# Prologue and first-batch schedule: the fused value-output weight products, their two halves split around the first head's scores on TensorE, ScalarE and VectorE

A Trainium2 kernel in raw Bass, reviewed for correctness before it was run.

## The reference

~~~python
import numpy as np
import jax
import jax.numpy as jnp
def _softmax(x, axis=-1):
    return jax.nn.softmax(x, axis=axis)
def _gelu(x):
    return jax.nn.gelu(x, approximate=True)
def _silu(x):
    return jax.nn.silu(x)
def _sigmoid(x):
    return jax.nn.sigmoid(x)
def _layernorm(x, axis=-1, eps=1e-05):
    m = jnp.mean(x, axis=axis, keepdims=True)
    v = jnp.var(x, axis=axis, keepdims=True)
    return (x - m) / jnp.sqrt(v + eps)
def _scatter_add(tgt, idx, src, axis=0):
    return tgt.at[idx].add(src)
def _segment_sum(src, seg, n):
    return jax.ops.segment_sum(src, seg, n)
kernel_name = 'mk_seq_preln_d1_jaxref_r8_8da034'
def setup_inputs(seed: int=0):
    np.random.seed(seed)
    _w = jnp.asarray
    def _L0_attn_setup():
        import jax, jax.numpy as jnp
        import numpy as np
        import math
        NUM_HEADS = 8
        EMB = 128
        HEAD_DIM = 128
        B, T = (1, 512)
        def sinusoidal_pe(T, d, dtype=jnp.float32):
            pos = jnp.arange(T, dtype=dtype)[:, None]
            inv_freq = jnp.exp(-math.log(10000.0) * jnp.arange(0, d, 2, dtype=dtype) / d)
            ang = pos * inv_freq[None, :]
            pe = jnp.zeros((T, d), dtype=dtype)
            pe = pe.at[:, 0::2].set(jnp.sin(ang))
            pe = pe.at[:, 1::2].set(jnp.cos(ang))
            return pe
        key = jax.random.key(seed)
        ks = jax.random.split(key, 6)
        s = lambda fan_in: 1.0 / math.sqrt(fan_in)
        x = jax.random.normal(ks[0], (B, T, EMB), dtype=jnp.float32)
        Wq = jax.random.normal(ks[1], (EMB, NUM_HEADS * HEAD_DIM), dtype=jnp.float32) * s(EMB)
        bq = jax.random.normal(ks[2], (NUM_HEADS * HEAD_DIM,), dtype=jnp.float32) * s(EMB)
        Wkv = jax.random.normal(ks[3], (EMB, 2 * HEAD_DIM), dtype=jnp.float32) * s(EMB)
        bkv = jax.random.normal(ks[4], (2 * HEAD_DIM,), dtype=jnp.float32) * s(EMB)
        Wo = jax.random.normal(ks[5], (NUM_HEADS * HEAD_DIM, EMB), dtype=jnp.float32) * s(NUM_HEADS * HEAD_DIM)
        return {'x': x, 'Wq': Wq, 'bq': bq, 'Wkv': Wkv, 'bkv': bkv, 'Wo': Wo}
    _L0_attn_in = _L0_attn_setup()
    def _L0_ffn_setup():
        import jax, jax.numpy as jnp
        import numpy as np
        NUM_EXPERTS_TOTAL = 9
        TOP_K = 2
        key = jax.random.key(seed)
        k0, k1, k2, k3, k4 = jax.random.split(key, 5)
        B, S, H, I = (2, 256, 128, 352)
        E = NUM_EXPERTS_TOTAL
        x = jax.random.normal(k0, (B, S, H), dtype=jnp.float32)
        Wr = jax.random.normal(k1, (H, E), dtype=jnp.float32) * 0.02
        Wg = jax.random.normal(k2, (E, H, I), dtype=jnp.float32) * 0.02
        Wu = jax.random.normal(k3, (E, H, I), dtype=jnp.float32) * 0.02
        Wd = jax.random.normal(k4, (E, I, H), dtype=jnp.float32) * 0.02
        return {'x': x, 'Wr': Wr, 'Wg': Wg, 'Wu': Wu, 'Wd': Wd}
    _L0_ffn_in = _L0_ffn_setup()
    _d = {'L0_attn_x': _L0_attn_in['x'], 'L0_attn_Wq': _L0_attn_in['Wq'], 'L0_attn_bq': _L0_attn_in['bq'], 'L0_attn_Wkv': _L0_attn_in['Wkv'], 'L0_attn_bkv': _L0_attn_in['bkv'], 'L0_attn_Wo': _L0_attn_in['Wo'], 'L0_ffn_Wr': _L0_ffn_in['Wr'], 'L0_ffn_Wg': _L0_ffn_in['Wg'], 'L0_ffn_Wu': _L0_ffn_in['Wu'], 'L0_ffn_Wd': _L0_ffn_in['Wd']}
    _x0 = _d['L0_attn_x']
    _d['L0_attn_x'] = jax.random.normal(jax.random.fold_in(jax.random.key(seed), 1), (8, 512, 128), dtype=_x0.dtype)
    del _x0
    return _d
def reference(L0_attn_x, L0_attn_Wq, L0_attn_bq, L0_attn_Wkv, L0_attn_bkv, L0_attn_Wo, L0_ffn_Wr, L0_ffn_Wg, L0_ffn_Wu, L0_ffn_Wd):
    def _L0_attn_ref(x, Wq, bq, Wkv, bkv, Wo):
        import jax, jax.numpy as jnp
        import numpy as np
        import math
        NUM_HEADS = 8
        EMB = 128
        HEAD_DIM = 128
        B, T = (1, 512)
        def sinusoidal_pe(T, d, dtype=jnp.float32):
            pos = jnp.arange(T, dtype=dtype)[:, None]
            inv_freq = jnp.exp(-math.log(10000.0) * jnp.arange(0, d, 2, dtype=dtype) / d)
            ang = pos * inv_freq[None, :]
            pe = jnp.zeros((T, d), dtype=dtype)
            pe = pe.at[:, 0::2].set(jnp.sin(ang))
            pe = pe.at[:, 1::2].set(jnp.cos(ang))
            return pe
        Bsz, Tlen, E = x.shape
        q = (x @ Wq + bq).reshape(Bsz, Tlen, NUM_HEADS, HEAD_DIM)
        kv = x @ Wkv + bkv
        k, v = (kv[..., :HEAD_DIM], kv[..., HEAD_DIM:])
        q = jnp.transpose(q, (0, 2, 1, 3))
        pe = sinusoidal_pe(Tlen, HEAD_DIM, x.dtype)
        q = q + pe[None, None, :, :]
        k = k + pe[None, :, :]
        scale = 1.0 / math.sqrt(HEAD_DIM)
        scores = jnp.einsum('bhqd,bkd->bhqk', q, k) * scale
        causal = jnp.tril(jnp.ones((Tlen, Tlen), dtype=bool))
        scores = jnp.where(causal[None, None, :, :], scores, jnp.finfo(scores.dtype).min)
        probs = jax.nn.softmax(scores, axis=-1)
        attn = jnp.einsum('bhqk,bkd->bhqd', probs, v)
        out = jnp.transpose(attn, (0, 2, 1, 3)).reshape(Bsz, Tlen, NUM_HEADS * HEAD_DIM)
        return out @ Wo
    def _L0_ffn_ref(x, Wr, Wg, Wu, Wd):
        import jax, jax.numpy as jnp
        import numpy as np
        NUM_EXPERTS_TOTAL = 9
        TOP_K = 2
        B, S, H = x.shape
        E = NUM_EXPERTS_TOTAL
        T = B * S
        logits = jnp.einsum('bsh,he->bse', x, Wr)
        probs = jax.nn.softmax(logits, axis=-1)
        topk_w, topk_idx = jax.lax.top_k(probs, TOP_K)
        topk_w = topk_w / jnp.sum(topk_w, axis=-1, keepdims=True)
        xf = x.reshape(T, H)
        wf = topk_w.reshape(T, TOP_K)
        idxf = topk_idx.reshape(T, TOP_K)
        cw = jnp.zeros((T, E), dtype=x.dtype).at[jnp.arange(T)[:, None], idxf].add(wf)
        gate = jax.nn.silu(jnp.einsum('th,ehi->tei', xf, Wg))
        hidden = gate * jnp.einsum('th,ehi->tei', xf, Wu)
        out = jnp.einsum('tei,eih,te->th', hidden, Wd, cw)
        return out.reshape(B, S, H)
    x = L0_attn_x
    x = x + _L0_attn_ref(_layernorm(x, axis=-1), L0_attn_Wq, L0_attn_bq, L0_attn_Wkv, L0_attn_bkv, L0_attn_Wo)
    x = x + _L0_ffn_ref(_layernorm(x, axis=-1), L0_ffn_Wr, L0_ffn_Wg, L0_ffn_Wu, L0_ffn_Wd)
    return x
_drawn_inputs = setup_inputs
def setup_inputs(seed=0):
    import zlib
    import numpy as np
    out = dict(_drawn_inputs(seed))
    spreads = {}
    factors = {'L0_attn_bq': 2.984,
     'L0_ffn_Wr': 8.0,
     'L0_ffn_Wg': 8.0,
     'L0_ffn_Wu': 8.0,
     'L0_ffn_Wd': 8.0}
    for name, (base, spread) in spreads.items():
        noise = np.random.default_rng([zlib.crc32(name.encode()), seed]).standard_normal(out[name].shape)
        drawn = base * np.exp(spread * noise) if base else spread * noise
        out[name] = jnp.asarray(drawn.astype(out[name].dtype))
    for name, factor in factors.items():
        out[name] = (out[name] * factor).astype(out[name].dtype)
    return out
~~~

## The kernel before

This version passed the check below.

Parts that the change does not touch are left out, as marked.

~~~python
from contextlib import ExitStack
import numpy as np
import concourse.bass as bass
from concourse import mybir
F32, F32R = mybir.dt.float32, mybir.dt.float32r
BF16, I32 = mybir.dt.bfloat16, mybir.dt.int32
ALU = mybir.AluOpType
ACT = mybir.ActivationFunctionType
AX = mybir.AxisListType
B, T, D = 8, 512, 128
H = 8
QT = T // 128
NTOK = B * T
NT = NTOK // 128
E, I, TOPK = 9, 352, 2
IC = 3
IP = IC * 128
SCALE = float(D) ** -0.5
EPS = 1e-5
NEG = -1.0e30
BIG = 3.0e38
ROW = D + 2
CAP = NTOK + 128
NX = 8
TILES = -(-(TOPK * NTOK // 128 + E - 1) // NX) * NX
SPARE = TILES - TOPK * NTOK // 128
PADS = E + SPARE
XS_ROWS = E * CAP + SPARE * 128
Y_ROWS = TOPK * NTOK + PADS * 128
SCATTERS = QT * TOPK
GROUPS = TILES // NX
FULL = -(-(TOPK * (B - 2) * T - E * 127) // 128)
EARLY = 3 * NX
assert EARLY <= FULL
PR = [128 * (qt * (qt + 1) // 2) for qt in range(QT + 1)]
VW_ORDER = [(0, 0), (1, 0), (0, 1), (1, 1), (2, 0), (3, 0), (2, 1), (3, 1)]
STEPS = 2 * H + 2 * 2 + 1 + (5 * TOPK + 1) + 4
C_ID = 0
C_MASK = C_ID + 128
C_LT = C_MASK + T
C_REV = C_LT + 128
C_THR = C_REV + QT * E
C_LE = C_THR + NT
C_J = C_LE + E * E
C_CAP = C_J + TILES
C_END = C_CAP + E
def constants():
# ... lines 48 to 52 left out
    c[:, C_REV:C_REV + QT * E] = np.tile(E - np.arange(E), QT)
# ... lines 54 to 68 left out
def block_kernel(nc, x, wq, bq, wkv, bkv, wo, wr, wg, wu, wd, consts, dest, positions, out):
    ctx = ExitStack()
    with ctx:
        def sb(name, shape, dt=F32):
            return ctx.enter_context(nc.sbuf_tensor(name, shape, dt))
        def sem(name):
            return ctx.enter_context(nc.semaphore(name))
        xs_dram = nc.dram_tensor("xs_dram", (XS_ROWS, ROW), F32, kind="Internal").ap()
        y_dram = nc.dram_tensor("y_dram", (Y_ROWS, D), F32, kind="Internal").ap()
# ... lines 78 to 167 left out
        bank = [ctx.enter_context(nc.psum_tensor(f"bank{i}", [128, 512], F32)) for i in range(8)]
        s_bank = [bank[0][:, 0:128], bank[0][:, 128:384], bank[1][:, 0:384], bank[2][:, 0:512]]
        t_bank = [bank[3], bank[4]]
        o_bank = bank[5]
        a_bank, b_bank = bank[6], bank[7]
        def r_bank(b):
            return bank[1] if isinstance(b, int) and b == B - 1 else b_bank
        ld_x0 = sem("ld_x0"); ld_x = sem("ld_x"); ld_kv = sem("ld_kv"); ld_q = sem("ld_q"); ld_o = sem("ld_o"); pool_pow = sem("pool_pow"); pool_e2 = sem("pool_e2"); pe_wvT = sem("pe_wvT"); act_wvT = sem("act_wvT"); pe_wvo = sem("pe_wvo"); pe_bvo = sem("pe_bvo"); pool_wsum = sem("pool_wsum"); ld_moe = sem("ld_moe")
        cast_done = sem("cast_done"); pad_ready = sem("pad_ready"); pad_out = sem("pad_out"); pad_zero = sem("pad_zero")
        dve_step = sem("dve_step")
        act_whi = sem("act_whi"); dve_wlo = sem("dve_wlo"); ld_gu = [sem("ld_gu0"), sem("ld_gu1")]
        pool_gu = sem("pool_gu"); act_qh = sem("act_qh"); pool_ql = sem("pool_ql"); act_kh = sem("act_kh")
        dve_kl = sem("dve_kl"); pool_step = sem("pool_step"); dve_xl = sem("dve_xl"); m_xTl = sem("m_xTl")
# ... lines 181 to 199 left out
        LD_KV, LD_Q, LD_O = 16 * 4, 16 * 2, 16 * 3
        LD_MOE = 16 * IC
# ... lines 202 to 205 left out
        def _(sp):
            xv = x.rearrange("b (t p) d -> p (b t) d", p=128)
            xs3 = x_all[:, :].rearrange("p (t d) -> p t d", d=D)
            sp.dma_start(xs3[:, 0:QT, :], xv[:, 0:QT, :]).then_inc(ld_x0, 16)
            for dst, src in ((cst[:, :], consts), (wkv_in, wkv), (bkv_sb[:, :], bkv), (pe_sb[:, :], positions)):
                sp.dma_start(dst, src).then_inc(ld_kv, 16)
            for dst, src in ((wq_in, wq), (bq_sb[:, :], bq)):
                sp.dma_start(dst, src).then_inc(ld_q, 16)
            for dst, src in ((wo_in.rearrange("p (h n) -> p h n", n=D), wo.rearrange("(h p) n -> p h n", p=D)),
                             (wr_sb[:, :], wr), (dst0[:, :], dest)):
                sp.dma_start(dst, src).then_inc(ld_o, 16)
# ... lines 217 to 237 left out
            def load_tile(g, i, row):
                if not (isinstance(g, int) and g == 0):
                    sp.wait_ge(y_out[i], g * 16)
                sp.dma_start(xs[:, i, :], xs_dram[bass.ds(row, 128), :]).then_inc(xs_in[i], 16)
# ... lines 242 to 275 left out
        def _(pool):
# ... lines 277 to 280 left out
            def dispatch(b, n, m):
                if n == 0:
                    pool.wait_ge(dve_slot, b + 1)
                    if not isinstance(b, int):
                        passed(pool)
                for i in range(n, m):
# ... lines 287 to 293 left out
            def query_rest(b, h):
                pool.wait_ge(act_qh, 8 * b + h + 1)
                pool.tensor_tensor(qT[1][:, h % 2, :], qT_in[:, h % 2, :], qT[0][:, h % 2, :].bitcast(F32),
                                   ALU.subtract).then_inc(pool_ql, 1)
            def split_expert(e):
                pool.wait_ge(ld_gu[e % 2], 32 * (e // 2 + 1))
                pool.tensor_copy(wgu_sb[0][:, e, :], wgu_in[:, e % 2, :]).then_inc(pool_step, 1)
                pool.wait_ge(pool_step, e + 1)
                pool.tensor_tensor(wgu_sb[1][:, e, :], wgu_in[:, e % 2, :],
                                   wgu_sb[0][:, e, :].bitcast(F32), ALU.subtract).then_inc(pool_gu, 1)
            def body(b, last):
                dispatch(b - 2, 0, SCATTERS // 2)
# ... lines 306 to 326 left out
            pool.wait_ge(ld_o, LD_O)
            n, halves = H * D // 2, wo_in
            for i in range(3):
                if i > 0:
                    pool.wait_ge(pool_wsum, i)
                pool.tensor_tensor(wo_sum[:, 0:n], halves[:, 0:n], halves[:, n:2 * n], ALU.add).then_inc(pool_wsum, 1)
                n, halves = n // 2, wo_sum
            query_rest(0, 0)
            query_rest(0, 1)
# ... lines 336 to 350 left out
            with pool.Fori(2, B - 1) as b:
                body(b, False)
            body(B - 1, True)
            dispatch(B - 2, 0, SCATTERS)
            release(B - 2)
            rstds(B - 1, 1)
            def results(g, i):
                pool.wait_ge(m_ys, g * NX + i + 1)
                if not isinstance(g, int):
                    passed(pool)
                pool.indirect_dma_start(
# ... lines 362 to 376 left out
        def _(pe):
            def pairs(out, w, x, start=True, stop=True):
                pe.matmul(out, w[0], x[0], start=start, stop=False)
                pe.matmul(out, w[0], x[1], start=False, stop=False)
                return pe.matmul(out, w[1], x[0], start=False, stop=stop)
            def cols(pair, a, b):
                return [t[:, a:b] for t in pair]
            def project_x(b, first):
                pe.wait_ge(dve_xn, b + 1)
                if not first:
                    pe.wait_ge(dve_lg, b - 1)
                for t in range(QT):
                    last = pe.transpose(b_bank[:, t * 128:(t + 1) * 128], xn[:, t, :], ident)
                last.then_inc(pe_xnT, 1)
            def project_k(b):
                pe.wait_ge(dve_xl, b + 1)
                if not isinstance(b, int) or b > 0:
                    pe.wait_ge(dve_q, 8 * b)
                pairs(a_bank[:, :], cols(wk_sb, 0, D), cols(xnT, 0, T)).then_inc(pe_k, 1)
            def values(b):
                for n, (kt, i) in enumerate(VW_ORDER):
                    if kt > 1:
                        pe.wait_ge((act_vw, dve_vw)[i], 4 * b + kt - 1)
                    elif (kt, i) == (0, 1):
                        pe.wait_ge(dve_q, 8 * b + 3)
                    out_bank = (t_bank, (a_bank, b_bank))[i][kt % 2]
                    pairs(out_bank[:, :], cols(xnT, kt * 128, (kt + 1) * 128),
                          cols(wvo_sb, i * 512, (i + 1) * 512)).then_inc(pe_vw, 1)
            def queries(b, h):
                if h == 0:
                    pe.wait_ge(dve_kT, b + 1)
                elif h == 3:
                    pe.wait_ge(dve_vw, 4 * b + 3)
                else:
                    pe.wait_ge(dve_q, 8 * b + h)
                pairs(a_bank[:, :], cols(wq_sb, h * D, (h + 1) * D), cols(xnT, 0, T)).then_inc(pe_q, 1)
            def scores(b, h, qt, odd):
                w = (qt + 1) * 128
                if qt == 0:
                    pe.wait_ge(dve_q, 8 * b + h + 1)
                    ins = pe.matmul(s_bank[0], qT_in[:, h % 2, 0:128], kT_in[:, odd, 0:w], start=True, stop=True)
                else:
                    if qt == 1:
# ... lines 420 to 425 left out
            def transposes(b, h, qt):
# ... lines 427 to 431 left out
                pe.wait_ge(dve_pn, n + 1)
                for kt in range(qt + 1):
                    last = pe.transpose(t_bank[qt % 2][:, kt * 128:(kt + 1) * 128],
                                        pr[:, h % 2, PR[qt] + kt * 128:PR[qt] + (kt + 1) * 128], ident)
                last.then_inc(pe_t, 1)
            def attend(b, h, first):
# ... lines 438 to 442 left out
                q3 = (QT - 1) * 128
                for kt in range(QT - 1):
                    pe.matmul(o_bank[:, kt * 128:q3], vw[:, kt, h * D:(h + 1) * D],
                              pT[:, h % 2, kt, kt * 128:q3], start=(h == 0 and kt == 0),
                              stop=False)
                pe.wait_ge(act_pT, 32 * b + 4 * h + 4)
                for kt in range(QT):
                    last = pe.matmul(o_bank[:, q3:], vw[:, kt, h * D:(h + 1) * D],
                                     pT[:, h % 2, kt, q3:], start=False,
                                     stop=(h == H - 1 and kt == QT - 1))
                last.then_inc(pe_av, 1)
            def residual(b, in_body):
# ... lines 455 to 465 left out
            def logits(b):
                pe.wait_ge(act_xn2T, b + 1)
                for t in range(QT):
                    last = pe.matmul(r_bank(b)[:, t * E:(t + 1) * E], xn2T[:, t * 128:(t + 1) * 128], wr_sb[:, :],
                                     start=True, stop=True)
                last.then_inc(pe_lg, 1)
            def ranks(b, in_body):
                if in_body:
                    pe.wait_ge(dve_xl, b + 3)
                pe.wait_ge(dve_oh, b + 1)
                w = QT * E
                rb = r_bank(b)
                pe.matmul(rb[:, 64:64 + w], lt_bf[:, :], oh_bf[:, :], start=True, stop=False)
                for t in range(1, QT):
                    pe.matmul(rb[:, 64 + t * E:64 + w], one_bf[:, :], oh_bf[:, 0:w - t * E],
                              start=False, stop=(t == QT - 1))
                for t in range(QT):
                    last = pe.matmul(rb[:, 128:128 + E], one_bf[:, :], oh_bf[:, t * E:(t + 1) * E],
                                     start=(t == 0), stop=(t == QT - 1))
                last.then_inc(pe_cnt, 1)
            def body(b, first, last, odd):
                for s in range(H):
                    prev = (b, s - 1) if s else (b - 1, H - 1)
                    behind = s > 0 or not first
                    if 0 < s < H - 2:
                        queries(b, s + 2)
                    if behind:
                        transposes(*prev, 0)
                        transposes(*prev, 1)
                    scores(b, s, 0, odd)
                    scores(b, s, 1, odd)
                    if behind:
                        transposes(*prev, 2)
                    scores(b, s, 2, odd)
                    if behind:
                        transposes(*prev, 3)
                    scores(b, s, 3, odd)
                    if not first and s == 4:
                        logits(b - 1)
                    if not first and s == (H - 2 if last else H - 1):
                        ranks(b - 1, not last)
                    if not last:
                        if s == H - 3:
                            project_x(b + 1, first)
                        if s == H - 2:
                            project_k(b + 1)
                    if behind:
                        attend(*prev, first or s == 0)
                    if s == 0:
                        queries(b, 2)
                        if first:
                            pe.wait_ge(dve_wlo, 4)
                        values(b)
                    if not first and s == 1:
                        residual(b - 1, True)
                    if not first and s == 3:
                        normed(b - 1)
                    if s >= H - 2 and not last:
                        queries(b + 1, s - (H - 2))
            pe.wait_ge(ld_kv, LD_KV)
            project_x(0, True)
            pe.transpose(o_bank[:, 0:D], wkv_in[:, D:2 * D], ident).then_inc(pe_wvT, 1)
            pe.wait_ge(dve_wlo, 1)
            project_k(0)
            pe.wait_ge(dve_wlo, 2)
            queries(0, 0)
            pe.wait_ge(act_wvT, 1)
            pe.wait_ge(ld_o, LD_O)
            pe.matmul(t_bank[0][:, :], wvT, wo_in[:, 0:512], start=True, stop=True).then_inc(pe_wvo, 1)
            queries(0, 1)
            pe.matmul(t_bank[1][:, :], wvT, wo_in[:, 512:1024], start=True, stop=True).then_inc(pe_wvo, 1)
            pe.wait_ge(pool_wsum, 3)
            pe.matmul(o_bank[:, 0:1], wo_sum[:, 0:D], bkv_sb[:, 1:2], start=True, stop=True).then_inc(pe_bvo, 1)
            body(0, True, False, 0)
            with pe.Fori(1, B - 2, 2) as b:
                body(b, False, False, 1)
                body(b + 1, False, False, 0)
            body(B - 1, False, True, 1)
            for qt in range(QT):
                transposes(B - 1, H - 1, qt)
            def flat(w):
                return w[:, :, :].rearrange("p e n -> p (e n)")
            wgu_flat = [flat(w) for w in wgu_sb]
            wd_flat = wd_sb[:, :, :, :].rearrange("p e c n -> p (e c n)")
            def experts(j, n):
                return nc.values_load_multi_w_load_instructions(
                    e_tab[0:1, bass.ds(j, n)], engines=(mybir.EngineType.PE,), min_val=0, max_val=E - 1,
                    skip_runtime_bounds_check_because="VectorE clamps them to the experts")[1]
            def m_transpose(g, i):
                pe.wait_ge(xs_in[i], g * 16 + 16)
                if not (isinstance(g, int) and g * NX + i == 0):
                    pe.wait_ge(m_xTl, g * NX + i)
                pe.transpose(bank[0][:, 0:D], xs[:, i, 0:D], ident).then_inc(m_xT, 1)
# ... lines 559 to 564 left out
            def m_hidden_t(g, i):
                j = g * NX + i
                pe.wait_ge(m_hid, j + 1)
                if not (isinstance(g, int) and j < 1):
                    pe.wait_ge(m_hTc, j)
                for c in range(IC):
# ... lines 571 to 573 left out
            def m_down(g, i, e, last_tile=False):
                j = g * NX + i
                if last_tile:
                    pe.wait_ge(m_hTc, j + 1)
                if not (isinstance(g, int) and j < 1):
                    pe.wait_ge(m_ys, j)
                for c in range(IC):
# ... lines 581 to 586 left out
            def expert_group(g, first, last):
                for i in range(NX):
# ... lines 589 to 597 left out
                    if first and i == 1:
                        pe.wait_ge(act_oT, B)
                    m_product(g, i, e[i], True)
                    if not (first and i < 2):
                        m_down(*tile(g, i - 2), old[i] if i < 2 else e[i - 2])
                    if isinstance(g, int):
                        if (g, i) == (0, 0):
                            residual(B - 1, False)
# ... lines 606 to 615 left out
            attend(B - 1, H - 1, False)
            expert_group(0, True, False)
            expert_group(1, False, False)
            pe.wait_ge(dve_tab, 3)
            with pe.Fori(2, GROUPS - 1) as g:
                expert_group(g, False, False)
            expert_group(GROUPS - 1, False, True)
            old = experts(TILES - 2, 2)
            m_hidden_t(GROUPS - 1, NX - 1)
            m_down(GROUPS - 1, NX - 2, old[0])
            m_down(GROUPS - 1, NX - 1, old[1], last_tile=True)
        @block.scalar
        def _(act):
            def project_x(b):
                act.wait_ge(pe_xnT, b + 1)
                act.copy(xnT[0][:, :], b_bank[:, :]).then_inc(act_xnT, 1)
            def project_k(b, odd):
                act.wait_ge(dve_kT, b + 1)
                act.copy(kT[0][:, odd, :], kT_in[:, odd, :]).then_inc(act_kh, 1)
            def values(b, kt):
                act.wait_ge(pe_vw, 8 * b + VW_ORDER.index((kt, 0)) + 1)
                act.copy(vw[:, kt, 0:512], t_bank[kt % 2][:, :]).then_inc(act_vw, 1)
            def output(b):
                act.wait_ge(pe_av, 8 * b + 8)
                act.activation(oT[:, :], o_bank[:, :], ACT.Identity, bias=bvo[:, 0:1]).then_inc(act_oT, 1)
            def queries(b, h):
                act.wait_ge(dve_q, 8 * b + h + 1)
                act.copy(qT[0][:, h % 2, :], qT_in[:, h % 2, :]).then_inc(act_qh, 1)
            def exps(b, h, qt):
                act.wait_ge(dve_negs, 32 * b + 4 * h + qt + 1)
                p = pr[:, h % 2, PR[qt]:PR[qt + 1]]
                act.activation(p, p, ACT.Exp,
                               bias=nmax[:, h % 2, qt:qt + 1], scale=-1.0,
                               accum_out=rsum[:, h % 2, qt:qt + 1]).then_inc(act_p, 1)
            def evacuate(b, h, qt, first):
                act.wait_ge(pe_t, 32 * b + 4 * h + qt + 1)
                if qt == 0 and not (first and h < 2):
                    act.wait_ge(pe_av, 8 * b + h - 1)
                act.copy(pT[:, h % 2, 0:qt + 1, qt * 128:(qt + 1) * 128],
                         t_bank[qt % 2][:, 0:(qt + 1) * 128].rearrange("p (k q) -> p k q", q=128)).then_inc(act_pT, 1)
            def normed(b):
                act.wait_ge(pe_xn2T, b + 1)
                act.copy(xn2T[:, :], r_bank(b)[:, :]).then_inc(act_xn2T, 1)
            def ratio(b):
                act.wait_ge(dve_gap, b + 1)
                act.activation(e2[:, :], gap[:, :], ACT.Exp).then_inc(act_e2, 1)
            def body(b, first, last, odd):
                for s in range(H):
                    prev = (b, s - 1) if s else (b - 1, H - 1)
                    behind = s > 0 or not first
                    if behind:
                        evacuate(*prev, 0, first)
                        evacuate(*prev, 1, first)
                    if 0 < s < H - 1:
                        queries(b, s + 1)
                    if s == 4 and not first:
                        normed(b - 1)
                    if behind:
                        evacuate(*prev, 2, first)
                    exps(b, s, 0)
                    exps(b, s, 1)
                    if behind:
                        evacuate(*prev, 3, first)
                    exps(b, s, 2)
                    exps(b, s, 3)
                    if s == 0:
                        queries(b, 1)
                    elif s == H - 1 and not last:
                        queries(b + 1, 0)
                    if s == 6 and not first:
                        ratio(b - 1)
                    if not last:
                        if s == H - 3:
                            project_x(b + 1)
                        if s == H - 2:
                            project_k(b + 1, 1 - odd)
                    if s == 0:
                        if not first:
                            output(b - 1)
                        for kt in range(QT):
                            values(b, kt)
            act.wait_ge(ld_kv, LD_KV)
            act.copy(wk_sb[0][:, :], wkv_in[:, 0:D]).then_inc(act_whi, 1)
            project_x(0)
            act.wait_ge(pe_wvT, 1)
            act.copy(wvT, o_bank[:, 0:D]).then_inc(act_wvT, 1)
            act.wait_ge(ld_q, LD_Q)
            act.copy(wq_sb[0][:, :], wq_in).then_inc(act_whi, 1)
            project_k(0, 0)
            queries(0, 0)
            for i in range(2):
                act.wait_ge(pe_wvo, i + 1)
                act.copy(wvo_sb[0][:, i * 512:(i + 1) * 512], t_bank[i][:, :]).then_inc(act_whi, 1)
            act.wait_ge(pe_bvo, 1)
            act.copy(bvo[:, :], o_bank[:, 0:1])
            body(0, True, False, 0)
            with act.Fori(1, B - 2, 2) as b:
                body(b, False, False, 1)
                body(b + 1, False, False, 0)
            body(B - 1, False, True, 1)
            for qt in range(QT):
                evacuate(B - 1, H - 1, qt, False)
            act.preload_act_table(ACT.Silu)
            def m_rows(g, i):
                j = g * NX + i
                act.wait_ge(m_xT, j + 1)
                act.copy(xsT[0][:, i % 2, :], bank[0][:, 0:D]).then_inc(m_xTc, 1)
            def m_silu(g, i):
                j = g * NX + i
                act.wait_ge(m_g, j + 1)
# ... lines 726 to 733 left out
            def expert_group(g, first, last):
                for i in range(NX):
# ... lines 736 to 738 left out
                    if not (first and i < 2):
                        m_result(*tile(g, i - 2))
                    if isinstance(g, int):
                        if (g, i) == (0, 4):
                            normed(B - 1)
            m_rows(0, 0)
            output(B - 1)
            expert_group(0, True, False)
            expert_group(1, False, False)
            with act.Fori(2, GROUPS - 1) as g:
                expert_group(g, False, False)
            expert_group(GROUPS - 1, False, True)
            m_result(GROUPS - 1, NX - 2)
            m_result(GROUPS - 1, NX - 1)
        @block.vector
        def _(dve):
# ... lines 755 to 761 left out
            def moments(b, which, st_, mv_):
                if not isinstance(b, int):
                    passed(dve)
                for t in range(QT):
                    ins = dve.bn_stats(st_[:, t, :], x_tile(b, t))
                link(ins)
                if not isinstance(b, int):
                    passed(dve)
                for t in range(QT):
# ... lines 771 to 773 left out
            def norm_in(b):
                if not isinstance(b, int) or b > 0:
                    dve.wait_ge(pe_xnT, b)
                dve.wait_ge(pool_rstd[0], b + 1)
                for t in range(QT):
                    ins = dve.tensor_scalar(xn[:, t, :], x_tile(b, t), mv[:, t, 0:1], rstd[:, 0, t:t + 1],
                                            ALU.subtract, ALU.mult)
                ins.then_inc(dve_xn, 1)
            def x_rest(b):
                dve.wait_ge(act_xnT, b + 1)
                dve.tensor_tensor(xnT[1][:, :], b_bank[:, :], xnT[0][:, :].bitcast(F32),
                                  ALU.subtract).then_inc(dve_xl, 1)
            def keys(b, odd):
                dve.wait_ge(pe_k, b + 1)
                dve.scalar_tensor_tensor(out=kT_in[:, odd, :], in0=a_bank[:, :], scalar=bkv_sb[:, 0:1],
                                         in1=pe_sb[:, :], op0=ALU.add, op1=ALU.add).then_inc(dve_kT, 1)
            def key_rest(b, odd):
                dve.wait_ge(act_kh, b + 1)
                dve.tensor_tensor(kT[1][:, odd, :], kT_in[:, odd, :], kT[0][:, odd, :].bitcast(F32),
                                  ALU.subtract).then_inc(dve_kl, 1)
            def values(b, kt):
                dve.wait_ge(pe_vw, 8 * b + VW_ORDER.index((kt, 1)) + 1)
                dve.tensor_copy(vw[:, kt, 512:1024], (a_bank, b_bank)[kt % 2][:, :]).then_inc(dve_vw, 1)
            def queries(b, h):
                dve.wait_ge(pe_q, 8 * b + h + 1)
                dve.scalar_tensor_tensor(out=qT_in[:, h % 2, :], in0=a_bank[:, :], scalar=bq_sb[:, h:h + 1],
                                         in1=pe_sb[:, :], op0=ALU.add, op1=ALU.add).then_inc(dve_q, 1)
            def masked(b, h, qt):
                n = 32 * b + 4 * h + qt
                dve.wait_ge(pe_s, n + (2 if qt == 0 else 1))
                w = (qt + 1) * 128
                if not isinstance(b, int):
                    passed(dve)
                dve.tensor_tensor_reduce(out=pr[:, h % 2, PR[qt]:PR[qt + 1]], in0=s_bank[qt],
# ... lines 808 to 830 left out
            def norm_mid(b):
                dve.wait_ge(rows_free, b + 1)
                dve.wait_ge(pool_rstd[1], b + 1)
                for t in range(QT):
                    dve.tensor_scalar(payload[:, t, :, 0:D],
                                      x_tile(b, t).rearrange("p (o d) -> p o d", o=1).broadcast_to((128, TOPK, D)),
                                      mv2[:, t, 0:1], rstd[:, 1, t:t + 1], ALU.subtract, ALU.mult)
                d = payload[:, :, :, D].bitcast(I32)
                dve.tensor_scalar(d, d, T, None, ALU.add).then_inc(dve_x2n, 1)
# ... lines 840 to 843 left out
            def choose(b, k):
# ... lines 845 to 856 left out
                else:
                    dve.tensor_tensor(oh_bf[:, :], oh[:, 0, :], oh[:, 1, :], ALU.add).then_inc(dve_oh, 1)
                    dve.tensor_tensor(gap[:, :], top[:, 1, :], top[:, 0, :], ALU.subtract).then_inc(dve_gap, 1)
            def place(b):
                if isinstance(b, int) and b == B - 1:
                    dve.wait_ge(pool_e2, 1)
                else:
# ... lines 864 to 883 left out
            def expert_tiles(early):
                link(dve.tensor_tensor(cnt[:, :], fill[:, :], cst[:, C_CAP:C_CAP + E], ALU.subtract))
                if early:
                    link(dve.tensor_scalar(cnt[:, :], cnt[:, :], -127.0, None, ALU.add))
# ... lines 888 to 890 left out
                if not early:
                    link(dve.tensor_tensor(ntile[:, :], ntile[:, :], taken[:, 0:E], ALU.subtract))
                link(dve.tensor_tensor(cumm[:, :].rearrange("p (e f) -> p e f", f=E),
                                       cst[:, C_LE:C_LE + E * E].rearrange("p (e f) -> p e f", f=E),
# ... lines 895 to 900 left out
            def tile_rows(early, n):
# ... lines 902 to 905 left out
                link(dve.reduce_sum(st[:, 0:n], k3, AX.X))
                link(dve.tensor_tensor(st[:, 0:n], cst[:, C_J:C_J + n], st[:, 0:n], ALU.subtract))
                if early:
                    link(dve.tensor_scalar(st[:, 0:n], st[:, 0:n], 128.0, None, ALU.mult))
                else:
                    link(dve.tensor_scalar(st[:, 0:n], st[:, 0:n], taken[:, 0:1], 128.0, ALU.add, ALU.mult))
                link(dve.scalar_tensor_tensor(out=rowf[:, 0:n], in0=ej[:, 0:n], scalar=float(CAP), in1=st[:, 0:n],
                                              op0=ALU.mult, op1=ALU.add))
                dve.tensor_copy(row_tab[:, at:at + n], rowf[:, 0:n])
                dve.tensor_scalar(e_tab[:, at:at + n], ej[:, 0:n], float(E - 1), None, ALU.min).then_inc(dve_tab, 1)
            def early_tiles():
                link(dve.memset(upto[:, 0:1], 0.0))
                link(dve.tensor_scalar(upto[:, 1:E + 1], cum[:, :], float(EARLY), None, ALU.min))
                dve.memset(taken[:, E:E + 1], 0.0)
                link(dve.tensor_tensor(taken[:, 0:E], upto[:, 1:E + 1], upto[:, 0:E], ALU.subtract))
            def late_rise():
                link(dve.tensor_tensor(rise[:, :], taken[:, 0:E], taken[:, 1:E + 1], ALU.subtract))
                link(dve.tensor_tensor(rise[:, :], rise[:, :], ntile[:, :], ALU.add))
            def body(b, first, last, odd):
                at = count["n"]
                for s in range(H):
                    for qt in range(QT):
                        masked(b, s, qt)
                    if s == 0:
                        queries(b, 1)
                    elif s + 2 < H:
                        queries(b, s + 2)
                    elif s == H - 2 and not last:
                        keys(b + 1, 1 - odd)
                    elif s == H - 1 and not last:
                        queries(b + 1, 0)
                    normalise(b, s)
                    if s == 0:
                        queries(b, 2)
                    if s == 0 and first:
                        for i in range(2):
                            dve.wait_ge(act_whi, 3 + i)
                            w = slice(i * 512, (i + 1) * 512)
                            dve.tensor_tensor(wvo_sb[1][:, w], t_bank[i][:, :], wvo_sb[0][:, w].bitcast(F32),
                                              ALU.subtract).then_inc(dve_wlo, 1)
                    if s == 0:
                        for kt in range(QT):
                            values(b, kt)
                    if not last:
                        if s == 0:
                            moments(b + 1, 0, stats, mv)
                        if s == 3:
                            norm_in(b + 1)
                        if s == H - 3:
                            x_rest(b + 1)
                        if s == H - 2:
                            key_rest(b + 1, 1 - odd)
                    if not first:
                        if s == 1:
                            residual(b - 1)
# ... lines 961 to 967 left out
                        if last and s == 0:
                            expert_tiles(True)
                        if last and s == 3:
                            tile_experts(EARLY)
                            tile_rows(True, EARLY)
                        if last and s == 5:
                            early_tiles()
# ... lines 975 to 980 left out
            def weight_rest(n, w, w_in):
                dve.wait_ge(act_whi, n + 1)
                dve.tensor_tensor(w[1][:, :], w_in, w[0][:, :].bitcast(F32), ALU.subtract).then_inc(dve_wlo, 1)
            weight_rest(0, wk_sb, wkv_in[:, 0:D])
            x_rest(0)
            weight_rest(1, wq_sb, wq_in)
            keys(0, 0)
            key_rest(0, 0)
            queries(0, 0)
            dve.wait_ge(ld_o, LD_O)
            dve.tensor_copy(lt_bf[:, :], cst[:, C_LT:C_LT + 128])
            dve.memset(one_bf[:, :], 1.0).then_inc(cast_done, 1)
            dve.tensor_copy(fill[:, :], cst[:, C_CAP:C_CAP + E])
            link(dve.tensor_copy(payload[:, :, :, D].bitcast(I32),
                                 dst0[:, 0:SCATTERS].rearrange("p (t k) -> p t k", k=TOPK)))
            dve.wait_ge(pad_zero, 1)
            dve.tensor_copy(padrows[:, :, D].bitcast(I32), dst0[:, SCATTERS:]).then_inc(pad_ready, 1)
            dve.wait_ge(ld_x, 16 * (B - 1))
            body(0, True, False, 0)
            count["base"], count["n"] = count["n"], 0
            before = count["base"]
            with dve.Fori(1, B - 2, 2) as b:
                count["base"], count["n"] = (b - 1) * STEPS + before, 0
                body(b, False, False, 1)
                body(b + 1, False, False, 0)
            count["base"], count["n"] = before + (B - 2) * STEPS, 0
            body(B - 1, False, True, 1)
            def m_hidden(g, i):
                j = g * NX + i
                dve.wait_ge(m_sg, j + 1)
                dve.wait_ge(m_u, j + 1)
                dve.tensor_tensor(hid[:, i % 2, 0:I], sg[:, i % 2, :], bank[4 + i % 2][:, 0:I],
                                  ALU.mult).then_inc(m_hid, 1)
# ... lines 1014 to 1017 left out
            def m_rows_rest(g, i):
                dve.wait_ge(m_xTc, g * NX + i + 1)
                dve.tensor_tensor(xsT[1][:, i % 2, :], bank[0][:, 0:D], xsT[0][:, i % 2, :].bitcast(F32),
                                  ALU.subtract).then_inc(m_xTl, 1)
            def tile(g, i):
                return (g + i // NX, i % NX)
            def expert_group(g, first, last):
                for i in range(NX):
# ... lines 1026 to 1029 left out
                    m_hidden(g, i)
                    if isinstance(g, int):
                        if (g, i) == (0, 0):
                            residual(B - 1)
# ... lines 1034 to 1053 left out
            link(dve.memset(hid[:, :, I:IP], 0.0))
            expert_group(0, True, False)
            expert_group(1, False, False)
            with dve.Fori(2, GROUPS - 1) as g:
                expert_group(g, False, False)
            expert_group(GROUPS - 1, False, True)
            m_hidden_t(GROUPS - 1, NX - 1)
            for b in range(B):
# ... lines 1062 to 1065 left out
INPUTS = ("L0_attn_x", "L0_attn_Wq", "L0_attn_bq", "L0_attn_Wkv", "L0_attn_bkv", "L0_attn_Wo",
          "L0_ffn_Wr", "L0_ffn_Wg", "L0_ffn_Wu", "L0_ffn_Wd")
def kernel(**inputs):
# ... lines 1069 to 1076 left out
    for name, a in given:
        arrays[name] = a
        args.append(nc.dram_tensor(name, a.shape, mybir.dt.from_np(a.dtype), kind="ExternalInput").ap())
    out = nc.dram_tensor("out", (B, T, D), F32, kind="ExternalOutput").ap()
# ... lines 1081 to 1084 left out
~~~

## The change

The product of the value and output weights is computed in two 512-column halves, and only the first is needed early. The change keeps half 0 in the prologue and moves half 1, with the bias product, behind the first head's scores, so that the first softmax starts sooner. VectorE takes the low part of half 0 before the first batch and of half 1 inside it. The single wait on both low parts becomes one wait per half inside `values`, so projections with half 0 can start while half 1 is still being split.

~~~diff
--- before.py
+++ after.py
@@ -394,8 +394,10 @@
                     pe.wait_ge(dve_q, 8 * b)
                 pairs(a_bank[:, :], cols(wk_sb, 0, D), cols(xnT, 0, T)).then_inc(pe_k, 1)
             def values(b):
                 for n, (kt, i) in enumerate(VW_ORDER):
+                    if kt == 0 and isinstance(b, int) and b == 0:
+                        pe.wait_ge(dve_wlo, 3 + i)
                     if kt > 1:
                         pe.wait_ge((act_vw, dve_vw)[i], 4 * b + kt - 1)
                     elif (kt, i) == (0, 1):
                         pe.wait_ge(dve_q, 8 * b + 3)
@@ -482,8 +484,15 @@
                 for t in range(QT):
                     last = pe.matmul(rb[:, 128:128 + E], one_bf[:, :], oh_bf[:, t * E:(t + 1) * E],
                                      start=(t == 0), stop=(t == QT - 1))
                 last.then_inc(pe_cnt, 1)
+            def value_weights(i):
+                pe.matmul(t_bank[i][:, :], wvT, wo_in[:, i * 512:(i + 1) * 512],
+                          start=True, stop=True).then_inc(pe_wvo, 1)
+                if i == 1:
+                    pe.wait_ge(pool_wsum, 3)
+                    pe.matmul(o_bank[:, 0:1], wo_sum[:, 0:D], bkv_sb[:, 1:2],
+                              start=True, stop=True).then_inc(pe_bvo, 1)
             def body(b, first, last, odd):
                 for s in range(H):
                     prev = (b, s - 1) if s else (b - 1, H - 1)
                     behind = s > 0 or not first
@@ -511,11 +520,11 @@
                             project_k(b + 1)
                     if behind:
                         attend(*prev, first or s == 0)
                     if s == 0:
+                        if first:
+                            value_weights(1)
                         queries(b, 2)
-                        if first:
-                            pe.wait_ge(dve_wlo, 4)
                         values(b)
                     if not first and s == 1:
                         residual(b - 1, True)
                     if not first and s == 3:
@@ -530,13 +539,10 @@
             pe.wait_ge(dve_wlo, 2)
             queries(0, 0)
             pe.wait_ge(act_wvT, 1)
             pe.wait_ge(ld_o, LD_O)
-            pe.matmul(t_bank[0][:, :], wvT, wo_in[:, 0:512], start=True, stop=True).then_inc(pe_wvo, 1)
+            value_weights(0)
             queries(0, 1)
-            pe.matmul(t_bank[1][:, :], wvT, wo_in[:, 512:1024], start=True, stop=True).then_inc(pe_wvo, 1)
-            pe.wait_ge(pool_wsum, 3)
-            pe.matmul(o_bank[:, 0:1], wo_sum[:, 0:D], bkv_sb[:, 1:2], start=True, stop=True).then_inc(pe_bvo, 1)
             body(0, True, False, 0)
             with pe.Fori(1, B - 2, 2) as b:
                 body(b, False, False, 1)
                 body(b + 1, False, False, 0)
@@ -634,8 +640,14 @@
                 act.copy(kT[0][:, odd, :], kT_in[:, odd, :]).then_inc(act_kh, 1)
             def values(b, kt):
                 act.wait_ge(pe_vw, 8 * b + VW_ORDER.index((kt, 0)) + 1)
                 act.copy(vw[:, kt, 0:512], t_bank[kt % 2][:, :]).then_inc(act_vw, 1)
+            def value_weights(i):
+                act.wait_ge(pe_wvo, i + 1)
+                act.copy(wvo_sb[0][:, i * 512:(i + 1) * 512], t_bank[i][:, :]).then_inc(act_whi, 1)
+                if i == 1:
+                    act.wait_ge(pe_bvo, 1)
+                    act.copy(bvo[:, :], o_bank[:, 0:1])
             def output(b):
                 act.wait_ge(pe_av, 8 * b + 8)
                 act.activation(oT[:, :], o_bank[:, :], ACT.Identity, bias=bvo[:, 0:1]).then_inc(act_oT, 1)
             def queries(b, h):
@@ -677,8 +689,10 @@
                     if behind:
                         evacuate(*prev, 3, first)
                     exps(b, s, 2)
                     exps(b, s, 3)
+                    if s == 0 and first:
+                        value_weights(1)
                     if s == 0:
                         queries(b, 1)
                     elif s == H - 1 and not last:
                         queries(b + 1, 0)
@@ -702,13 +716,9 @@
             act.wait_ge(ld_q, LD_Q)
             act.copy(wq_sb[0][:, :], wq_in).then_inc(act_whi, 1)
             project_k(0, 0)
             queries(0, 0)
-            for i in range(2):
-                act.wait_ge(pe_wvo, i + 1)
-                act.copy(wvo_sb[0][:, i * 512:(i + 1) * 512], t_bank[i][:, :]).then_inc(act_whi, 1)
-            act.wait_ge(pe_bvo, 1)
-            act.copy(bvo[:, :], o_bank[:, 0:1])
+            value_weights(0)
             body(0, True, False, 0)
             with act.Fori(1, B - 2, 2) as b:
                 body(b, False, False, 1)
                 body(b + 1, False, False, 0)
@@ -920,8 +930,13 @@
                 link(dve.tensor_tensor(taken[:, 0:E], upto[:, 1:E + 1], upto[:, 0:E], ALU.subtract))
             def late_rise():
                 link(dve.tensor_tensor(rise[:, :], taken[:, 0:E], taken[:, 1:E + 1], ALU.subtract))
                 link(dve.tensor_tensor(rise[:, :], rise[:, :], ntile[:, :], ALU.add))
+            def value_weights_rest(i):
+                dve.wait_ge(act_whi, 3 + i)
+                w = slice(i * 512, (i + 1) * 512)
+                dve.tensor_tensor(wvo_sb[1][:, w], t_bank[i][:, :], wvo_sb[0][:, w].bitcast(F32),
+                                  ALU.subtract).then_inc(dve_wlo, 1)
             def body(b, first, last, odd):
                 at = count["n"]
                 for s in range(H):
                     for qt in range(QT):
@@ -937,13 +952,9 @@
                     normalise(b, s)
                     if s == 0:
                         queries(b, 2)
                     if s == 0 and first:
-                        for i in range(2):
-                            dve.wait_ge(act_whi, 3 + i)
-                            w = slice(i * 512, (i + 1) * 512)
-                            dve.tensor_tensor(wvo_sb[1][:, w], t_bank[i][:, :], wvo_sb[0][:, w].bitcast(F32),
-                                              ALU.subtract).then_inc(dve_wlo, 1)
+                        value_weights_rest(1)
                     if s == 0:
                         for kt in range(QT):
                             values(b, kt)
                     if not last:
@@ -994,8 +1005,9 @@
             link(dve.tensor_copy(payload[:, :, :, D].bitcast(I32),
                                  dst0[:, 0:SCATTERS].rearrange("p (t k) -> p t k", k=TOPK)))
             dve.wait_ge(pad_zero, 1)
             dve.tensor_copy(padrows[:, :, D].bitcast(I32), dst0[:, SCATTERS:]).then_inc(pad_ready, 1)
+            value_weights_rest(0)
             dve.wait_ge(ld_x, 16 * (B - 1))
             body(0, True, False, 0)
             count["base"], count["n"] = count["n"], 0
             before = count["base"]
~~~

## The check

The check is the build for the chip, then a run in the instruction-level simulator with its race detector on. The run must end, and the outputs must be finite and agree with the reference within bounds. The ways it can end:

A. it passes
B. a data race: two accesses to the same memory (SBUF, PSUM or DRAM) that nothing orders, a PSUM bank conflict among them
C. a semaphore race: a wait that different increments can meet, or an increment or clear that is not ordered with a wait and can change what the wait sees
D. deadlock or hang: instructions wait on each other for ever, whether the build finds the cycle, the simulator stops, or the run times out
E. NaN or inf turns up in an output or on the way
F. wrong values: finite, but they differ from the reference by more than the check allows
G. a read of memory that was never written or still holds another tile's data, or an access out of bounds
H. the build refuses the kernel: no space, an operand or instruction that the hardware rules do not allow, or a check of the builder such as low-precision accumulation
I. the chip stops the program with an error

## The review, before the run

**Highest risk: `t_bank[1]` in batch 0.**

TensorE now runs this in `body(0)` at s = 0, after `scores(0, 0, 3)`:
- `value_weights(1)` writes `t_bank[1]` and raises `pe_wvo` to 2, then makes the bias product.
- `queries(0, 2)` writes `a_bank`.
- `values(0)` follows.

Two engines read half 1 out of `t_bank[1]`:
- ScalarE's `value_weights(1)` copies it and raises `act_whi` to 4.
- VectorE's `value_weights_rest(1)` waits `act_whi` 4, subtracts, and raises `dve_wlo` to 4.

Only `dve_wlo >= 4` says that both reads are over. The old code had `pe.wait_ge(dve_wlo, 4)` ahead of all of `values(b)`.

Walking `VW_ORDER` for b = 0:
- (0, 0) has kt == 0 and waits `dve_wlo` 3. It writes `t_bank[0]`.
- (1, 0) has kt = 1. The new test needs kt == 0, `kt > 1` is false, and the `elif` names (0, 1), so there is no wait. Its bank is `t_bank[1]`.
- (0, 1) waits `dve_wlo` 4 and then `dve_q` 3. It writes `a_bank`.

The wait for half 1 therefore stands one product after the write that needs it. It was placed by which half of `wvo_sb` is read, while the bank is chosen by `kt % 2`.

**Could an earlier wait cover (1, 0)?**
- `dve_wlo` 3 comes from `value_weights_rest(0)`, which VectorE issues before `body(0)`. It says nothing of half 1.
- `queries(0, 2)` waits `dve_q` 2, raised by VectorE's `queries(0, 1)`. That comes before `normalise(0, 0)`, `queries(0, 2)` and `value_weights_rest(1)`.
- `pool_wsum` 3 comes from the sums of `wo_in` and has no link to these reads.

Nothing orders the write after either read.

The overlap is also real in time. After `dve_q` 2, TensorE has three matmuls for `queries(0, 2)` and three for (0, 0), then starts (1, 0). ScalarE must finish `exps(0, 0, 3)` before its copy. VectorE must finish `normalise(0, 0)`, wait for `pe_q` 3, do `queries(0, 2)` and wait for `act_whi` 4. The subtraction can read product (1, 0) in place of the weights. The Trainium skill's "PSUM — Partial Sum Buffer" page also counts a TensorE write beside another engine's read of one bank and quadrant as a collision.

**Half 0.** `t_bank[0]` is written after `act_wvT` 1 and `ld_o`. ScalarE reads it on `pe_wvo` 1 and VectorE on `act_whi` 3. The next write, (0, 0), waits `dve_wlo` 3. Safe.

**Operand halves of `wvo_sb`.** (0, 0) and (1, 0) read columns 0:512 after `dve_wlo` 3. (0, 1) and (1, 1) read 512:1024 after 4. Safe.

**`o_bank`.** The bias product follows the `act_wvT` wait. ScalarE copies `bvo` on `pe_bvo` 1, before any `act_pT` increment. The first visible `attend` write sits under waits partly left out, but needs evacuated `pT`, which follows that copy on ScalarE. Appears safe.

**Counts.** `dve_wlo` goes 1, 2 (`weight_rest`), 3, 4. `act_whi` goes 1, 2, 3, 4. `pe_wvo` reaches 2 and `pe_bvo` 1. Each has one incrementing engine and none is in a loop, so no semaphore race.

**Deadlock.** VectorE's half 1 needs `act_whi` 4, which needs `pe_wvo` 2, and ScalarE's copy of `bvo` needs `pe_bvo` 1; TensorE issues both before any wait on half 1. VectorE's `queries(0, 2)` needs `pe_q` 3, issued before `values`. ScalarE's exps precede its half 1. No cycle.

**Later batches.** The new wait is limited to integer b == 0, so the loop and the last batch are unchanged.

**Open.** `wvT`, `wo_in` and `wo_sum` may be views of other buffers whose declarations are not shown. Half 1 now reads them after the first head's scores, with nothing to order the reads against the writes of `pr` by `masked(0, 0, *)`.

**Shapes, dtypes, numerics.** Same operands and same split as before.

Least trust: the unguarded (1, 0) product of `values(0)`.

A 3%, B 90%, C 1%, D 1%, E 0.5%, F 3%, G 0.5%, H 0.5%, I 0.5%

Forecast: B

## The result

The version failed with a data race.

~~~text
PsumBankConflict: PSUM bank conflict (core 0): PE WRITE(bank4) and the earlier Activation READ(bank4) both use PSUM bank 4, partitions 0-31, and nothing orders them: the earlier instruction is Activation instruction #12 and engine PE is only synchronized with Activation instructions through #7. Two engines may not access one 2048-byte PSUM bank within the same 32-partition quadrant at the same time, reads included and whether or not their bytes overlap (here partitions 0-127 on Activation and 0-127 on PE): the bank is one single-ported RAM per partition and the hardware does not arbitrate. On trn2 the NEFF runs to completion and NRT reports TRAINIUM_NC_ERROR_TYPE_PSUM_COLLISION (NRT_EXEC_COMPLETED_WITH_ERR, code 1004), a colliding read can return corrupted data and a colliding Activation or DVE write is mostly dropped; measured for every pairing of a PE write, an Activation read or write and a DVE read or write in one block, clean across quadrants and across banks. Order the two with a semaphore wait, or put them on different banks. (neuron-cc's scheduler fences such pairs, in a pass concourse does not run; Tile serializes the accesses to each PSUM bank.)
Prior Instruction I-4652 : ACT TensorCopy wait:S[pe_wvo]>=2 out=[dt.float32r@wvo_sb0_set+512:[[1024, 128], [1, 512]]] in=[dt.float32@bank4_set:[[512, 128], [1, 512]]]  update:S[act_whi]++1
Current Instruction I-947 :  PE Matmult out=[dt.float32@bank4_set:[[512, 128], [1, 512]]] in=[dt.float32r@wvo_sb0_set:[[1024, 128], [1, 512]], dt.float32r@xnT0_set+128:[[512, 128], [1, 128]]] start_tensor_calc=True stop_tensor_calc=False tile_size=(128, 128) tile_position=(0, 0) 
~~~

## The repair

A later version passed the same check. Against the failing version:

~~~diff
--- before.py
+++ after.py
@@ -164,18 +164,19 @@
         wq_in, wkv_in, wo_in, wvT, wo_sum = carve(
             pT_flat, [(1, H * D), (1, 2 * D), (1, H * D), (1, D), (1, H * D // 2)])
         vw_flat = vw[:, :, :].rearrange("p k n -> p (k n)")
         y_in = [[f[:, b * T:(b + 1) * T] for f in (pT_flat, vw_flat)] for b in range(B)]
         bank = [ctx.enter_context(nc.psum_tensor(f"bank{i}", [128, 512], F32)) for i in range(8)]
         s_bank = [bank[0][:, 0:128], bank[0][:, 128:384], bank[1][:, 0:384], bank[2][:, 0:512]]
         t_bank = [bank[3], bank[4]]
         o_bank = bank[5]
         a_bank, b_bank = bank[6], bank[7]
+        wvo_bank = [t_bank[0], b_bank]
         def r_bank(b):
             return bank[1] if isinstance(b, int) and b == B - 1 else b_bank
         ld_x0 = sem("ld_x0"); ld_x = sem("ld_x"); ld_kv = sem("ld_kv"); ld_q = sem("ld_q"); ld_o = sem("ld_o"); pool_pow = sem("pool_pow"); pool_e2 = sem("pool_e2"); pe_wvT = sem("pe_wvT"); act_wvT = sem("act_wvT"); pe_wvo = sem("pe_wvo"); pe_bvo = sem("pe_bvo"); pool_wsum = sem("pool_wsum"); ld_moe = sem("ld_moe")
         cast_done = sem("cast_done"); pad_ready = sem("pad_ready"); pad_out = sem("pad_out"); pad_zero = sem("pad_zero")
         dve_step = sem("dve_step")
         act_whi = sem("act_whi"); dve_wlo = sem("dve_wlo"); ld_gu = [sem("ld_gu0"), sem("ld_gu1")]
         pool_gu = sem("pool_gu"); act_qh = sem("act_qh"); pool_ql = sem("pool_ql"); act_kh = sem("act_kh")
         dve_kl = sem("dve_kl"); pool_step = sem("pool_step"); dve_xl = sem("dve_xl"); m_xTl = sem("m_xTl")
         dve_xn = sem("dve_xn"); dve_kT = sem("dve_kT"); dve_vw = sem("dve_vw"); dve_q = sem("dve_q")
@@ -480,19 +481,19 @@
                 pe.matmul(rb[:, 64:64 + w], lt_bf[:, :], oh_bf[:, :], start=True, stop=False)
                 for t in range(1, QT):
                     pe.matmul(rb[:, 64 + t * E:64 + w], one_bf[:, :], oh_bf[:, 0:w - t * E],
                               start=False, stop=(t == QT - 1))
                 for t in range(QT):
                     last = pe.matmul(rb[:, 128:128 + E], one_bf[:, :], oh_bf[:, t * E:(t + 1) * E],
                                      start=(t == 0), stop=(t == QT - 1))
                 last.then_inc(pe_cnt, 1)
             def value_weights(i):
-                pe.matmul(t_bank[i][:, :], wvT, wo_in[:, i * 512:(i + 1) * 512],
+                pe.matmul(wvo_bank[i][:, :], wvT, wo_in[:, i * 512:(i + 1) * 512],
                           start=True, stop=True).then_inc(pe_wvo, 1)
                 if i == 1:
                     pe.wait_ge(pool_wsum, 3)
                     pe.matmul(o_bank[:, 0:1], wo_sum[:, 0:D], bkv_sb[:, 1:2],
                               start=True, stop=True).then_inc(pe_bvo, 1)
             def body(b, first, last, odd):
                 for s in range(H):
                     prev = (b, s - 1) if s else (b - 1, H - 1)
                     behind = s > 0 or not first
@@ -637,19 +638,19 @@
                 act.copy(xnT[0][:, :], b_bank[:, :]).then_inc(act_xnT, 1)
             def project_k(b, odd):
                 act.wait_ge(dve_kT, b + 1)
                 act.copy(kT[0][:, odd, :], kT_in[:, odd, :]).then_inc(act_kh, 1)
             def values(b, kt):
                 act.wait_ge(pe_vw, 8 * b + VW_ORDER.index((kt, 0)) + 1)
                 act.copy(vw[:, kt, 0:512], t_bank[kt % 2][:, :]).then_inc(act_vw, 1)
             def value_weights(i):
                 act.wait_ge(pe_wvo, i + 1)
-                act.copy(wvo_sb[0][:, i * 512:(i + 1) * 512], t_bank[i][:, :]).then_inc(act_whi, 1)
+                act.copy(wvo_sb[0][:, i * 512:(i + 1) * 512], wvo_bank[i][:, :]).then_inc(act_whi, 1)
                 if i == 1:
                     act.wait_ge(pe_bvo, 1)
                     act.copy(bvo[:, :], o_bank[:, 0:1])
             def output(b):
                 act.wait_ge(pe_av, 8 * b + 8)
                 act.activation(oT[:, :], o_bank[:, :], ACT.Identity, bias=bvo[:, 0:1]).then_inc(act_oT, 1)
             def queries(b, h):
                 act.wait_ge(dve_q, 8 * b + h + 1)
                 act.copy(qT[0][:, h % 2, :], qT_in[:, h % 2, :]).then_inc(act_qh, 1)
@@ -928,19 +929,19 @@
                 link(dve.tensor_scalar(upto[:, 1:E + 1], cum[:, :], float(EARLY), None, ALU.min))
                 dve.memset(taken[:, E:E + 1], 0.0)
                 link(dve.tensor_tensor(taken[:, 0:E], upto[:, 1:E + 1], upto[:, 0:E], ALU.subtract))
             def late_rise():
                 link(dve.tensor_tensor(rise[:, :], taken[:, 0:E], taken[:, 1:E + 1], ALU.subtract))
                 link(dve.tensor_tensor(rise[:, :], rise[:, :], ntile[:, :], ALU.add))
             def value_weights_rest(i):
                 dve.wait_ge(act_whi, 3 + i)
                 w = slice(i * 512, (i + 1) * 512)
-                dve.tensor_tensor(wvo_sb[1][:, w], t_bank[i][:, :], wvo_sb[0][:, w].bitcast(F32),
+                dve.tensor_tensor(wvo_sb[1][:, w], wvo_bank[i][:, :], wvo_sb[0][:, w].bitcast(F32),
                                   ALU.subtract).then_inc(dve_wlo, 1)
             def body(b, first, last, odd):
                 at = count["n"]
                 for s in range(H):
                     for qt in range(QT):
                         masked(b, s, qt)
                     if s == 0:
                         queries(b, 1)
                     elif s + 2 < H:
~~~

## Which parts matter

Each of these was run through the same check:

- only the part of the repair at lines 173 to 173 (from `def r_bank(b):`) of the failing version: failed with a data race, as before
- the repair without its part at lines 489 to 489 (from `pe.matmul(t_bank[i][:, :], wvT, wo_in[:, i * 512:(i + 1) * 512],`) of the failing version: gave wrong values ("output 0 (8, 512, 128): relative error 1.832e+00 (under 2e-2 is asked for); farthest at (0, 0, 0): 119.3987808227539 for -5.879438400268555")
- the repair without its part at lines 646 to 646 (from `act.copy(wvo_sb[0][:, i * 512:(i + 1) * 512], t_bank[i][:, :]).then_in`) of the failing version: read memory that it had not written, or went out of bounds ("RuntimeError: Attempt to read data for psum tensor bank4 (id: 5) accessed memory that's uninitialized")
- the repair without its part at lines 937 to 937 (from `dve.tensor_tensor(wvo_sb[1][:, w], t_bank[i][:, :], wvo_sb[0][:, w].bi`) of the failing version: failed with a data race ("PsumBankConflict: PSUM bank conflict (core 0): DVE READ(bank4) and the earlier PE WRITE(bank4) both use PSUM bank 4, partitions 0-31, and nothing orders them: the earlier instruction is PE instruction #36 and engine DVE is only synchronized with PE instructions through #30. Two engines may not access one 2048-byte PSUM bank within the same 32-partition quadrant at the same time, reads included and whether or not their bytes overlap (here partitions 0-127 on PE and 0-127 on DVE): the bank is one single-ported RAM per partition and the hardware does not ar")

## Why

**The fault.** In batch 0 the second half of the value-output weights sits in `t_bank[1]`, which is `bank[4]`. `value_weights(1)` on TensorE puts it there. ScalarE copies it out, and VectorE subtracts from it in `value_weights_rest(1)`. `dve_wlo` 4 says that both reads are over.

TensorE then enters `values(0)`, whose order is (0, 0), (1, 0), (0, 1), (1, 1). The new wait is guarded by `if kt == 0 and isinstance(b, int) and b == 0:`. So (0, 0) waits for 3 and (0, 1) waits for 4. The projection (1, 0) between them waits for nothing, yet `out_bank = (t_bank, (a_bank, b_bank))[i][kt % 2]` sends it to `t_bank[1]`. The wait follows `i`, the half of `wvo_sb` read as an operand; within one half the bank follows `kt % 2`. The single `pe.wait_ge(dve_wlo, 4)` that was removed had covered both.

**The message fits by count.** Counted from 1, ScalarE's shown instructions are the copies of `wk_sb`, `xnT`, `wvT`, `wq_sb`, `kT`, `qT` and half 0 (#7), four exps (#8 to #11), and the copy of half 1 (#12). TensorE's last link to ScalarE is `dve_wlo` 3, which VectorE raises after `act_whi` 3, so it reaches #7. The reported write reads `wvo_sb0_set` from offset 0 and `xnT0_set+128`, which is the first matmul of (1, 0).

**The repair.** `wvo_bank = [t_bank[0], b_bank]` moves half 1 to `bank[7]`, and three lines follow it there: TensorE's write, ScalarE's copy and VectorE's subtraction.
- Before that write, `b_bank` is free. `project_k(0)` has waited for `dve_xl` 1, which VectorE raises after ScalarE's copy and its own read of the bank.
- After it, the first batch-0 product into `b_bank` is (1, 1). It follows the `dve_wlo` 4 wait at (0, 1) in TensorE's order.
- (1, 0) now writes a bank that nobody is reading.

This cures the race. The waits themselves did not change; the bank moved to where they protect it.

**The parts.** All four lines are needed.
- The new name alone is unused, and the same race remains.
- Without TensorE's line, the readers take `bank[7]`, which by the code still holds `project_x(0)`'s transposes. The run gave finite wrong values, 119.3987808227539 for -5.879438400268555.
- Without ScalarE's line, it reads `bank4` before anything wrote it.
- Without VectorE's line, its read of `bank4` conflicts with PE #36. If each of the first head's scores 1 to 3 is three matmuls (those lines are left out), #36 is the last matmul of (1, 0), and #30, the last that VectorE had seen, is the last of `queries(0, 2)`. So VectorE's read is unordered against (1, 0) as well.

A smaller repair would keep the banks and make (1, 0) wait for `dve_wlo` 4. That was not run, and it would hold back that product.

**Not settled.** The failing run stopped at the first conflict, so it does not show what VectorE would have read or how far the output would have been off.

## On a chip

Yes, it can do harm if the accesses overlap: the Trainium skill's page "PSUM — Partial Sum Buffer" says that a TensorE write beside another engine's read of one bank and quadrant raises a collision error (status 1004) and mostly corrupts the read. By the code, even without an overlap in the same cycle, VectorE could read product (1, 0) instead of the weights and form a wrong low part. No chip run is shown, so how often the timing would meet is open.

## The review in hindsight

The review forecast B and named the exact product. The deciding step was to walk `VW_ORDER` with the new condition and write down, for each product up to (0, 1), both its wait and its bank: "It was placed by which half of `wvo_sb` is read, while the bank is chosen by `kt % 2`." It then tried three earlier waits (`dve_wlo` 3, `dve_q` 2, `pool_wsum` 3) as a possible cover and ruled out all three. The tool's synchronization limit, ScalarE #7, agrees with its reading of `dve_wlo` 3.

It left the operands `wvT`, `wo_in` and `wo_sum` open, with a worry about writes to `pr`. The context lines of the repair show them carved from `pT_flat`. The first shown write of `pT` is ScalarE's `evacuate` for the first head. It comes after ScalarE's own waits on `pe_wvo` 2 and `pe_bvo` 1, so that doubt closes. Those declarations were left out of the printed code, so this is no fault of the review.

## What to carry to other kernels

When one wait is split into several finer ones, list for each instruction after it every operand it reads and the bank it writes, and check that each still has a wait. A wait placed by the data read need not protect the bank written when the two are indexed differently. Moving a buffer to another PSUM bank must reach its writer and all its readers together: here each line left behind gave its own failure, whether wrong values, an unwritten read or a new bank conflict.
